# Hand-synchronised Bass kernel: LSTM, linear attention, second LSTM and FFN with residuals, on five engine programs

A Trainium2 kernel in raw Bass, reviewed for correctness before it was run.

## The reference

~~~python
import numpy as np
import jax
import jax.numpy as jnp
def _softmax(x, axis=-1):
    return jax.nn.softmax(x, axis=axis)
def _gelu(x):
    return jax.nn.gelu(x, approximate=True)
def _silu(x):
    return jax.nn.silu(x)
def _sigmoid(x):
    return jax.nn.sigmoid(x)
def _layernorm(x, axis=-1, eps=1e-05):
    m = jnp.mean(x, axis=axis, keepdims=True)
    v = jnp.var(x, axis=axis, keepdims=True)
    return (x - m) / jnp.sqrt(v + eps)
def _scatter_add(tgt, idx, src, axis=0):
    return tgt.at[idx].add(src)
def _segment_sum(src, seg, n):
    return jax.ops.segment_sum(src, seg, n)
kernel_name = 'mk_adaln_attn_ffn_d1_seqx_r8_466056'
def setup_inputs(seed: int=0):
    np.random.seed(seed)
    _w = jnp.asarray
    def _rec_inputs():
        import jax
        import jax.numpy as jnp
        _rk = jax.random.key(seed)
        x = -0.0003929 + 0.9999 * jax.random.normal(jax.random.fold_in(_rk, 1), (16, 128, 128), jnp.float32)
        _lenS = 128 - jax.random.randint(jax.random.fold_in(_rk, 7), (16,), 0, max(1, 128 // 4) + 1, jnp.int32)
        _lenS2 = 128 - jax.random.randint(jax.random.fold_in(_rk, 8), (16,), 0, max(1, 128 // 4) + 1, jnp.int32)
        cond_1024 = 0.00513981 + 1.0024 * jax.random.normal(jax.random.fold_in(_rk, 11), (16, 128), jnp.float32)
        return (x, cond_1024)
    x, cond_1024 = _rec_inputs()
    def _L0_cond_setup():
        import jax, jax.numpy as jnp
        import numpy as np
        D = 128
        H = 128
        key = jax.random.key(seed)
        k1, k2, k3, k4 = jax.random.split(key, 4)
        x = jax.random.normal(k1, (32, 64, D), dtype=jnp.float32)
        h0 = jax.random.normal(k2, (32, H), dtype=jnp.float32)
        Wx = jax.random.normal(k3, (D, 4 * H), dtype=jnp.float32) / jnp.sqrt(float(D))
        Wh = jax.random.normal(k4, (H, 4 * H), dtype=jnp.float32) / jnp.sqrt(float(H))
        b = jnp.zeros((4 * H,), dtype=jnp.float32)
        return {'x': x, 'h0': h0, 'Wx': Wx, 'Wh': Wh, 'b': b}
    _L0_cond_all = _L0_cond_setup()
    _L0_cond_in = {k: v for k, v in _L0_cond_all.items() if k in ('Wx', 'Wh', 'b')}
    del _L0_cond_all
    def _L0_attn_setup():
        import jax, jax.numpy as jnp
        import numpy as np
        import math
        IN_DIM = 128
        LATENT_DIM = 32
        OUT_DIM = 128
        def _kaiming(key, fan_out, fan_in):
            std = math.sqrt(2.0 / fan_in)
            return jax.random.normal(key, (fan_out, fan_in), dtype=jnp.float32) * std
        key = jax.random.key(seed)
        kx, kt, kp, kg = jax.random.split(key, 4)
        x = jax.random.normal(kx, (8, 512, IN_DIM), dtype=jnp.float32)
        W_theta = _kaiming(kt, LATENT_DIM, IN_DIM)
        W_phi = _kaiming(kp, LATENT_DIM, IN_DIM)
        W_g = _kaiming(kg, OUT_DIM, IN_DIM)
        return {'x': x, 'W_theta': W_theta, 'W_phi': W_phi, 'W_g': W_g}
    _L0_attn_all = _L0_attn_setup()
    _L0_attn_in = {k: v for k, v in _L0_attn_all.items() if k in ('W_theta', 'W_phi', 'W_g')}
    del _L0_attn_all
    def _L0_cond2_setup():
        import jax, jax.numpy as jnp
        import numpy as np
        import math
        N, T, D, H = (64, 64, 128, 128)
        key = jax.random.key(seed)
        k1, k2, k3, k4 = jax.random.split(key, 4)
        x = jax.random.normal(k1, (N, T, D), dtype=jnp.float32)
        h0 = jax.random.normal(k2, (N, H), dtype=jnp.float32)
        Wx = jax.random.normal(k3, (D, 4 * H), dtype=jnp.float32) / math.sqrt(D)
        Wh = jax.random.normal(k4, (H, 4 * H), dtype=jnp.float32) / math.sqrt(H)
        b = jnp.zeros((4 * H,), dtype=jnp.float32)
        return {'x': x, 'h0': h0, 'Wx': Wx, 'Wh': Wh, 'b': b}
    _L0_cond2_all = _L0_cond2_setup()
    _L0_cond2_in = {k: v for k, v in _L0_cond2_all.items() if k in ('Wx', 'Wh', 'b')}
    del _L0_cond2_all
    def _L0_ffn_setup():
        import jax, jax.numpy as jnp
        import numpy as np
        HIDDEN = 128
        INTER = 512
        key = jax.random.key(seed)
        k1, k2, k3, k4, k5 = jax.random.split(key, 5)
        hidden_states = jax.random.normal(k1, (4, 256, HIDDEN), dtype=jnp.float32)
        W1 = jax.random.normal(k2, (HIDDEN, INTER), dtype=jnp.float32) * (1.0 / np.sqrt(HIDDEN))
        b1 = jax.random.normal(k3, (INTER,), dtype=jnp.float32) * 0.02
        W2 = jax.random.normal(k4, (INTER, HIDDEN), dtype=jnp.float32) * (1.0 / np.sqrt(INTER))
        b2 = jax.random.normal(k5, (HIDDEN,), dtype=jnp.float32) * 0.02
        return {'hidden_states': hidden_states, 'W1': W1, 'b1': b1, 'W2': W2, 'b2': b2}
    _L0_ffn_all = _L0_ffn_setup()
    _L0_ffn_in = {k: v for k, v in _L0_ffn_all.items() if k in ('W1', 'b1', 'W2', 'b2')}
    del _L0_ffn_all
    return {'x': x, 'cond_1024': cond_1024, 'L0_cond_Wx': _L0_cond_in['Wx'], 'L0_cond_Wh': _L0_cond_in['Wh'], 'L0_cond_b': _L0_cond_in['b'], 'L0_attn_W_theta': _L0_attn_in['W_theta'], 'L0_attn_W_phi': _L0_attn_in['W_phi'], 'L0_attn_W_g': _L0_attn_in['W_g'], 'L0_cond2_Wx': _L0_cond2_in['Wx'], 'L0_cond2_Wh': _L0_cond2_in['Wh'], 'L0_cond2_b': _L0_cond2_in['b'], 'L0_ffn_W1': _L0_ffn_in['W1'], 'L0_ffn_b1': _L0_ffn_in['b1'], 'L0_ffn_W2': _L0_ffn_in['W2'], 'L0_ffn_b2': _L0_ffn_in['b2']}
def reference(x, cond_1024, L0_cond_Wx, L0_cond_Wh, L0_cond_b, L0_attn_W_theta, L0_attn_W_phi, L0_attn_W_g, L0_cond2_Wx, L0_cond2_Wh, L0_cond2_b, L0_ffn_W1, L0_ffn_b1, L0_ffn_W2, L0_ffn_b2):
    import jax
    import jax.numpy as jnp
    def _L0_cond_ref(x, h0, Wx, Wh, b):
        import jax, jax.numpy as jnp
        import numpy as np
        D = 128
        H = 128
        Hdim = h0.shape[1]
        x_proj = jnp.einsum('ntd,df->ntf', x, Wx) + b
        def step(carry, xp_t):
            prev_h, prev_c = carry
            h_bar = xp_t + prev_h @ Wh
            i = jax.nn.sigmoid(h_bar[:, 0:Hdim])
            f = jax.nn.sigmoid(h_bar[:, Hdim:2 * Hdim])
            o = jax.nn.sigmoid(h_bar[:, 2 * Hdim:3 * Hdim])
            g = jnp.tanh(h_bar[:, 3 * Hdim:4 * Hdim])
            next_c = f * prev_c + i * g
            next_h = o * jnp.tanh(next_c)
            return ((next_h, next_c), next_h)
        c0 = jnp.zeros_like(h0)
        xs = jnp.swapaxes(x_proj, 0, 1)
        _, hs = jax.lax.scan(step, (h0, c0), xs)
        return jnp.swapaxes(hs, 0, 1)
    def _L0_attn_ref(x, W_theta, W_phi, W_g):
        import jax, jax.numpy as jnp
        import numpy as np
        import math
        IN_DIM = 128
        LATENT_DIM = 32
        OUT_DIM = 128
        def _kaiming(key, fan_out, fan_in):
            std = math.sqrt(2.0 / fan_in)
            return jax.random.normal(key, (fan_out, fan_in), dtype=jnp.float32) * std
        theta_x = jnp.einsum('bnf,lf->bnl', x, W_theta)
        phi_x = jnp.einsum('bnf,lf->bnl', x, W_phi)
        fun_g_x = jnp.einsum('bnf,of->bno', x, W_g)
        scale = 1.0 / math.sqrt(IN_DIM)
        att = jnp.einsum('bnl,bml->bnm', theta_x, phi_x) * scale
        return jnp.einsum('bnm,bmo->bno', att, fun_g_x)
    def _L0_cond2_ref(x, h0, Wx, Wh, b):
        import jax, jax.numpy as jnp
        import numpy as np
        import math
        N, T, D, H = (64, 64, 128, 128)
        Hdim = h0.shape[1]
        c0 = jnp.zeros_like(h0)
        xW = jnp.einsum('ntd,dk->tnk', x, Wx) + b
        def step(carry, xw_t):
            prev_h, prev_c = carry
            a = xw_t + prev_h @ Wh
            i = jax.nn.sigmoid(a[:, :Hdim])
            f = jax.nn.sigmoid(a[:, Hdim:2 * Hdim])
            o = jax.nn.sigmoid(a[:, 2 * Hdim:3 * Hdim])
            g = jnp.tanh(a[:, 3 * Hdim:])
            next_c = f * prev_c + i * g
            next_h = o * jnp.tanh(next_c)
            return ((next_h, next_c), next_h)
        _, hs = jax.lax.scan(step, (h0, c0), xW)
        return jnp.transpose(hs, (1, 0, 2))
    def _L0_ffn_ref(hidden_states, W1, b1, W2, b2):
        import jax, jax.numpy as jnp
        import numpy as np
        HIDDEN = 128
        INTER = 512
        h = jax.nn.relu(jnp.einsum('bsh,hi->bsi', hidden_states, W1) + b1)
        return jnp.einsum('bsi,ih->bsh', h, W2) + b2
    x = x + _L0_attn_ref(_L0_cond_ref(x, cond_1024, L0_cond_Wx, L0_cond_Wh, L0_cond_b), L0_attn_W_theta, L0_attn_W_phi, L0_attn_W_g)
    x = x + _L0_ffn_ref(_L0_cond2_ref(x, cond_1024, L0_cond2_Wx, L0_cond2_Wh, L0_cond2_b), L0_ffn_W1, L0_ffn_b1, L0_ffn_W2, L0_ffn_b2)
    return x
_drawn_inputs = setup_inputs
def setup_inputs(seed=0):
    import zlib
    import numpy as np
    out = dict(_drawn_inputs(seed))
    spreads = {'L0_cond_b': (0.0, 0.1), 'L0_cond2_b': (0.0, 0.294)}
    factors = {'L0_ffn_b1': 4.233, 'L0_ffn_b2': 2.885}
    for name, (base, spread) in spreads.items():
        noise = np.random.default_rng([zlib.crc32(name.encode()), seed]).standard_normal(out[name].shape)
        drawn = base * np.exp(spread * noise) if base else spread * noise
        out[name] = jnp.asarray(drawn.astype(out[name].dtype))
    for name, factor in factors.items():
        out[name] = (out[name] * factor).astype(out[name].dtype)
    return out
~~~

## The kernel

A first version; none has passed the check yet.

The kernel runs two 128-step LSTM recurrences over 16 sequences in transposed layout (features on partitions), with softmax-free attention between them and a two-layer FFN at the end. Sigmoids become tanh of half the argument, so the state is kept as 2c and 2h and the spare factors are folded into the weights. Input projections for the next 8-step chunk go into the idle one of two PSUM bank pairs while the current chunk steps. In the second recurrence the FFN, residual and store of the previous chunk run in the gaps, paced by counting semaphores.

~~~python
import math
from contextlib import ExitStack
import concourse.bass as bass
from concourse import mybir
def build(nc, x, cond, l1_wx, l1_wh, l1_b, w_theta, w_phi, w_g,
          l2_wx, l2_wh, l2_b, f_w1, f_b1, f_w2, f_b2, out):
    f32 = mybir.dt.float32
    ALU = mybir.AluOpType
    ACT = mybir.ActivationFunctionType
    NB, T, D = x.shape
    H = D
    LAT = w_theta.shape[0]
    P = 128
    CH = P // NB
    NCH = T // CH
    ITER = NCH // 2
    STEPS = 2 * CH
    NJ = f_w1.shape[1] // P
    FILL = 2
    GI, GF, GO, GG = range(4)
    FIG = [GG, GF, GI]
    SC_OUT = 1.0 / math.sqrt(D) / 8.0
    ctx = ExitStack()
    with ctx:
        def sb(name, shape, dt=f32):
            return ctx.enter_context(nc.sbuf_tensor(name, shape, dt))
        def ps(name):
            return ctx.enter_context(nc.psum_tensor(name, [P, 512], f32))
        def sem(name):
            return ctx.enter_context(nc.semaphore(name))
        x_rows = sb("x_rows", [P, NCH, D])
        xT = sb("xT", [P, NCH + 1, P])
        x2T = sb("x2T", [P, NCH + 1, P])
        ident = sb("ident", [P, P])
        ones = sb("ones", [P, P])
        wx = [sb(f"wx{n}", [P, 4 * H]) for n in (1, 2)]
        wh = [sb(f"wh{n}", [P, 4 * H]) for n in (1, 2)]
        bias = [sb(f"bias{n}", [P, 4 * H]) for n in (1, 2)]
        cond_rows = sb("cond_rows", [NB, H])
        h0 = sb("h0", [P, NB])
        wtp = sb("wtp", [P, 2, D])
        wg_rows = sb("wg_rows", [P, D])
        proj = sb("proj", [P, 2, D])
        w1 = sb("w1", [P, NJ * P])
        w2 = sb("w2", [P, NJ, D])
        b1 = sb("b1", [P, NJ])
        b2 = sb("b2", [P, D])
        gates = sb("gates", [P, 2, 4 * NB])
        ogate = sb("ogate", [P, NB])
        prods = sb("prods", [P, 2 * NB])
        tanhc = sb("tanhc", [P, NB])
        ring = sb("ring", [P, STEPS, NB])
        hist = sb("hist", [P, NCH, P])
        hpg = sb("hpg", [P, 2, 2, 2 * D])
        pb = sb("pb", [P, NB, D])
        xin = sb("xin", [P, 2, P])
        xres = sb("xres", [P, 2, P])
        relu = sb("relu", [P, NJ, P])
        y_sb = sb("y_sb", [P, 2, D])
        fig = [ps("fig0"), ps("fig1")]
        ob = [ps("ob0"), ps("ob1")]
        bankU, bankV, bankY, bankW = ps("bankU"), ps("bankV"), ps("bankY"), ps("bankW")
        s_id = sem("s_id")
        s_w1l = sem("s_w1l")
        s_w2l = sem("s_w2l")
        s_x0 = sem("s_x0")
        s_xr = sem("s_xr")
        s_setA = sem("s_setA")
        s_setB = sem("s_setB")
        s_scale = sem("s_scale")
        s_tr = sem("s_tr")
        quad_done = sem("quad_done")
        h0_done = sem("h0_done")
        proj_done = sem("proj_done")
        fig_ready = [sem("fig_ready1"), sem("fig_ready2")]
        o_ready = [sem("o_ready1"), sem("o_ready2")]
        gates_done = [sem("gates_done1"), sem("gates_done2")]
        tanh_done = [sem("tanh_done1"), sem("tanh_done2")]
        prod_done = [sem("prod_done1"), sem("prod_done2")]
        c_ready = [sem("c_ready1"), sem("c_ready2")]
        h_ready = [sem("h_ready1"), sem("h_ready2")]
        hist_saved = [sem("hist_saved0"), sem("hist_saved1")]
        a_mm1 = sem("a_mm1")
        a_cp1 = sem("a_cp1")
        a_mm2 = sem("a_mm2")
        a_cp2 = sem("a_cp2")
        a_mm3 = sem("a_mm3")
        x2_done = sem("x2_done")
        xin_loaded = [sem("xin_loaded0"), sem("xin_loaded1")]
        xres_loaded = [sem("xres_loaded0"), sem("xres_loaded1")]
        xp_done = sem("xp_done")
        u_ready = sem("u_ready")
        relu_done = sem("relu_done")
        y_ready = sem("y_ready")
        y_copied = sem("y_copied")
        y_stored = [sem("y_stored0"), sem("y_stored1")]
        block = ctx.enter_context(nc.Block())
        def gate_cols(g):
            return slice(g * H, (g + 1) * H)
        x_tb = x.rearrange("b (c t) d -> t b c d", t=CH)
        out_tb = out.rearrange("b (c t) d -> c t b d", t=CH)
        @block.sync
        def _(sp):
            sp.dma_start(cond_rows[:], cond).then_inc(s_x0, 16)
            for t in range(CH):
                sp.dma_start(x_rows[NB * t:NB * t + NB, :, :], x_tb[t]).then_inc(s_xr, 16)
            with sp.Fori(0, ITER) as i:
                for half in range(2):
                    sp.wait_ge(h_ready[0], i * STEPS + (CH * (half + 1) + 1))
                    sp.dma_start(hist[:, bass.ds(i * 2 + half, 1), :],
                                 ring[:, CH * half:CH * half + CH, :].rearrange("p t b -> p (t b)").unsqueeze(1)
                                 ).then_inc(hist_saved[half], 16)
            sp.wait_ge(x2_done, NB)
            sp.dma_start(xin[:, 0, :], x2T[:, 0, :]).then_inc(xin_loaded[0], 16)
            sp.wait_ge(s_setB, 2)
            sp.dma_start(xres[:, 1, :], x2T[:, NCH, :]).then_inc(xres_loaded[1], 16)
            sp.sem_inc(y_stored[1], 16)
            def bring(i, half):
                c = i * 2 + half
                sp.wait_ge(y_ready, c)
                sp.dma_start(xres[:, half:half + 1, :], x2T[:, bass.ds(c, 1), :]).then_inc(xres_loaded[half], 16)
                sp.wait_ge(xp_done, c)
                sp.dma_start(xin[:, 1 - half:2 - half, :], x2T[:, bass.ds(c + 1, 1), :]).then_inc(xin_loaded[1 - half], 16)
            def store(c, slot, count):
                sp.wait_ge(y_copied, count)
                sp.dma_start(out_tb[c], y_sb[:, slot, :]).then_inc(y_stored[slot], 16)
            bring(0, 0)
            bring(0, 1)
            store(0, 0, 2)
            with sp.Fori(1, ITER) as i:
                bring(i, 0)
                c1 = sp.snap(i * 2 - 1)
                sp.wait_ge(y_copied, c1 + 2)
                sp.dma_start(out_tb[bass.ds(c1, 1)].rearrange("o t b d -> (o t) b d"), y_sb[:, 1, :]).then_inc(y_stored[1], 16)
                bring(i, 1)
                c2 = sp.snap(i * 2)
                sp.wait_ge(y_copied, c2 + 2)
                sp.dma_start(out_tb[bass.ds(c2, 1)].rearrange("o t b d -> (o t) b d"), y_sb[:, 0, :]).then_inc(y_stored[0], 16)
            store(NCH - 1, 1, NCH + 1)
            for slot in range(2):
                sp.wait_ge(y_stored[slot], 16 * (NCH // 2 + slot))
        @block.gpsimd
        def _(pool):
            nc.gpsimd.memset(ident[:], 0.0).then_inc(s_id, 1)
            pool.wait_ge(s_id, 1)
            nc.gpsimd.affine_select(out=ident[:], in_=ident[:], compare_op=ALU.not_equal, fill=1.0, base=0,
                                    pattern=[[-1, P]], channel_multiplier=1).then_inc(s_id, 1)
            nc.gpsimd.memset(bias[1][:], 0.0).then_inc(s_setA, 1)
            nc.gpsimd.memset(wtp[:], 0.0).then_inc(s_setA, 1)
            pool.wait_ge(s_setA, 2)
            pool.dma_start(bias[1][0:1, :], l2_b.unsqueeze(0)).then_inc(s_w2l, 16)
            pool.dma_start(wtp[0:LAT, 0, :], w_theta).then_inc(s_w2l, 16)
            pool.dma_start(wtp[0:LAT, 1, :], w_phi).then_inc(s_w2l, 16)
            pool.dma_start(wg_rows[:], w_g).then_inc(s_w2l, 16)
            pool.dma_start(wx[1][:], l2_wx).then_inc(s_w2l, 16)
            pool.dma_start(wh[1][:], l2_wh).then_inc(s_w2l, 16)
            pool.dma_start(w1[:], f_w1).then_inc(s_w2l, 16)
            pool.dma_start(w2[:], f_w2.rearrange("(j p) d -> p j d", p=P)).then_inc(s_w2l, 16)
            pool.dma_start(b1[:], f_b1.rearrange("(j p) -> p j", p=P), allow_slow_non_contiguous=True).then_inc(s_w2l, 16)
            pool.dma_start(b2[:], f_b2.unsqueeze(0).broadcast_to([P, D])).then_inc(s_w2l, 16)
            nc.gpsimd.memset(xT[:, NCH, :], 0.0).then_inc(s_setB, 1)
            nc.gpsimd.memset(x2T[:, NCH, :], 0.0).then_inc(s_setB, 1)
            pool.wait_ge(s_w2l, 160)
            for n, src in enumerate((wx[1], wh[1], bias[1])):
                by = 0.5 if n == 1 else 1.0
                nc.gpsimd.tensor_scalar(src[:, 0:3 * H], src[:, 0:3 * H], 0.5 * by, None, ALU.mult).then_inc(s_setB, 1)
                if n == 1:
                    nc.gpsimd.tensor_scalar(src[:, 3 * H:], src[:, 3 * H:], by, None, ALU.mult).then_inc(s_setB, 1)
            nc.gpsimd.tensor_scalar(w1[:], w1[:], 0.5, None, ALU.mult).then_inc(s_setB, 1)
        SETB = 2 + 4 + 1
        @block.tensor
        def _(pe):
            def project_gate(layer, p, g, rhs):
                if g == GO:
                    dst = ob[p][:, 0:P]
                    first = True
                else:
                    k = FIG.index(g)
                    dst = fig[p][:, 0:3 * P].rearrange("p (t g b) -> p t g b", g=3, b=NB)[:, :, k, :]
                    first = k == 0
                r = rhs.rearrange("p (t b) -> p t b", b=NB) if g != GO else rhs
                o = ones[:, :].rearrange("p (t b) -> p t b", b=NB) if g != GO else ones[:, :]
                nc.tensor.matmul(dst, wx[layer][:, gate_cols(g)], r, start=first, stop=False, skip_group_check=True)
                return nc.tensor.matmul(dst, bias[layer][:, gate_cols(g)], o, start=False, stop=False,
                                        skip_group_check=True)
            def step(layer, s, count):
                p, t = s // CH, s % CH
                prev = ring[:, (s - 1) % STEPS, :]
                pe.wait_ge(h_ready[layer], count)
                for k, g in enumerate(FIG):
                    c0 = (3 * t + k) * NB
                    last = nc.tensor.matmul(fig[p][:, c0:c0 + NB], wh[layer][:, gate_cols(g)], prev,
                                            start=False, stop=True, skip_group_check=True)
                last.then_inc(fig_ready[layer], 1)
                nc.tensor.matmul(ob[p][:, NB * t:NB * t + NB], wh[layer][:, gate_cols(GO)], prev,
                                 start=False, stop=True, skip_group_check=True).then_inc(o_ready[layer], 1)
            pe.wait_ge(s_id, 2)
            pe.wait_ge(s_x0, 16)
            nc.tensor.transpose(bankW[:, 0:NB], cond_rows[:], ident[0:NB, 0:NB]).then_inc(s_tr, 1)
            pe.wait_ge(s_xr, 16 * CH)
            for q in range(NCH // 4):
                bank = (bankU, bankV)[q % 2]
                if q >= 2:
                    pe.wait_ge(quad_done, q - 1)
                for c in range(4):
                    last = nc.tensor.transpose(bank[:, c * P:c * P + P], x_rows[:, 4 * q + c, :], ident[:])
                last.then_inc(s_tr, 1)
            pe.wait_ge(quad_done, 1)
            pe.wait_ge(s_scale, 6)
            for g in FIG + [GO]:
                project_gate(0, 0, g, xT[:, 0, :])
            pe.wait_ge(quad_done, NCH // 4)
            pe.wait_ge(h0_done, 1)
            pe.wait_ge(s_setB, 1)
            with pe.Fori(0, ITER) as i:
                for s in range(STEPS):
                    p, t = s // CH, s % CH
                    step(0, s, i * STEPS + (s + 1))
                    if t < 4:
                        g = (FIG + [GO])[t]
                        rhs = xT[:, bass.ds(i * 2 + (p + 1), 1), :].rearrange("p c n -> p (c n)")
                        project_gate(0, 1 - p, g, rhs)
                    else:
                        for _ in range(FILL):
                            nc.tensor.matmul(bankW[:, 0:P], ones[:], ident[:], start=True, stop=True)
            pe.wait_ge(s_w2l, 160)
            nc.tensor.matmul(bankU[:, 0:P], wtp[:, 1, :], wtp[:, 0, :], start=True, stop=True).then_inc(s_tr, 1)
            nc.tensor.transpose(bankV[:, 0:P], wg_rows[:], ident[:]).then_inc(s_tr, 1)
            pe.wait_ge(proj_done, 2)
            for half in range(2):
                pe.wait_ge(hist_saved[half], 16 * ITER)
            hist_b = hist[:].rearrange("p c (t b) -> p b (c t)", b=NB)
            mm1 = [bankU, bankV]
            for pair in range(NB // 2):
                if pair >= 2:
                    pe.wait_ge(a_cp1, pair - 1)
                for k in range(2):
                    last = nc.tensor.matmul(mm1[pair % 2][:, 256 * k:256 * k + 256], hist_b[:, 2 * pair + k, :],
                                            proj[:].rearrange("p a n -> p (a n)"), start=True, stop=True)
                last.then_inc(a_mm1, 1)
                if pair >= 1:
                    q = pair - 1
                    pe.wait_ge(a_cp1, q + 1)
                    if q >= 2:
                        pe.wait_ge(a_cp2, q - 1)
                    for k in range(2):
                        last = nc.tensor.matmul((bankY, bankW)[q % 2][:, P * k:P * k + P], hpg[:, q % 2, k, 0:D],
                                                hpg[:, q % 2, k, D:2 * D], start=True, stop=True)
                    last.then_inc(a_mm2, 1)
            q = NB // 2 - 1
            pe.wait_ge(a_cp1, q + 1)
            pe.wait_ge(a_cp2, q - 1)
            for k in range(2):
                last = nc.tensor.matmul((bankY, bankW)[q % 2][:, P * k:P * k + P], hpg[:, q % 2, k, 0:D],
                                        hpg[:, q % 2, k, D:2 * D], start=True, stop=True)
            last.then_inc(a_mm2, 1)
            for b in range(NB):
                pe.wait_ge(a_cp2, b // 2 + 1)
                if b >= 2:
                    pe.wait_ge(x2_done, b - 1)
                nc.tensor.matmul((bankU, bankV)[b % 2][:, 0:P], pb[:, b, :], hist_b[:, b, :],
                                 start=True, stop=True).then_inc(a_mm3, 1)
            pe.wait_ge(s_setB, SETB)
            pe.wait_ge(xin_loaded[0], 16)
            for g in FIG + [GO]:
                last = project_gate(1, 0, g, xin[:, 0, :])
            last.then_inc(xp_done, 1)
            def ffn_up(half, j):
                return nc.tensor.matmul((bankU, bankV)[j // 2][:, P * (j % 2):P * (j % 2) + P],
                                        w1[:, j * P:j * P + P],
                                        ring[:, CH * half:CH * half + CH, :].rearrange("p t b -> p (t b)"),
                                        start=True, stop=True)
            def ffn_down(j):
                return nc.tensor.matmul(bankY[:, 0:D], relu[:, j, :], w2[:, j, :], start=False, stop=(j == NJ - 1))
            def residual(half):
                return nc.tensor.matmul(bankY[:, 0:D], xres[:, half, :], ident[:], start=True, stop=False)
            with pe.Fori(0, ITER) as i:
                for s in range(STEPS):
                    p, t = s // CH, s % CH
                    step(1, s, i * STEPS + (s + 1))
                    c = i * 2 + p
                    if t == 0:
                        for j in range(2):
                            last = ffn_up(1 - p, j)
                        last.then_inc(u_ready, 1)
                    if t == 1:
                        for j in range(2, 4):
                            last = ffn_up(1 - p, j)
                        last.then_inc(u_ready, 1)
                    if t == 2:
                        pe.wait_ge(xres_loaded[1 - p], i * 16 + 16)
                        pe.wait_ge(y_copied, c)
                        residual(1 - p)
                    if t == 3:
                        pe.wait_ge(relu_done, c * 4 + 2)
                        ffn_down(0)
                        ffn_down(1)
                    if t == 4:
                        pe.wait_ge(relu_done, c * 4 + 4)
                        ffn_down(2)
                        ffn_down(3).then_inc(y_ready, 1)
                    if t == 5:
                        pe.wait_ge(xin_loaded[1 - p], i * 16 + 16 * (p + 1))
                        project_gate(1, 1 - p, FIG[0], xin[:, 1 - p, :])
                    if t == 6:
                        project_gate(1, 1 - p, FIG[1], xin[:, 1 - p, :])
                    if t == 7:
                        project_gate(1, 1 - p, FIG[2], xin[:, 1 - p, :])
                        project_gate(1, 1 - p, GO, xin[:, 1 - p, :]).then_inc(xp_done, 1)
            pe.wait_ge(h_ready[1], T + 1)
            for j in range(4):
                last = ffn_up(1, j)
                if j % 2:
                    last.then_inc(u_ready, 1)
            pe.wait_ge(xres_loaded[1], 16 * (ITER + 1))
            pe.wait_ge(y_copied, NCH)
            residual(1)
            for j in range(4):
                if j % 2 == 0:
                    pe.wait_ge(relu_done, 4 * NCH + 2 + j)
                last = ffn_down(j)
            last.then_inc(y_ready, 1)
        @block.scalar
        def _(act):
            act.dma_start(wx[0][:], l1_wx).then_inc(s_w1l, 16)
            act.dma_start(wh[0][:], l1_wh).then_inc(s_w1l, 16)
            act.wait_ge(s_scale, 1)
            act.dma_start(bias[0][0:1, :], l1_b.unsqueeze(0)).then_inc(s_w1l, 16)
            act.wait_ge(s_id, 2)
            nc.scalar.activation(tanhc[:, 0:1], ident[:, 0:1], ACT.Tanh)
            act.wait_ge(s_tr, 1)
            nc.scalar.mul(h0[:], bankW[:, 0:NB], 2.0).then_inc(h0_done, 1)
            def step(layer, s, n):
                p, t = s // CH, s % CH
                n1 = n + 1
                act.wait_ge(fig_ready[layer], n1)
                nc.scalar.activation(gates[:, s % 2, NB:4 * NB], fig[p][:, 3 * NB * t:3 * NB * (t + 1)],
                                     ACT.Tanh).then_inc(gates_done[layer], 1)
                act.wait_ge(o_ready[layer], n1)
                nc.scalar.activation(ogate[:], ob[p][:, NB * t:NB * t + NB], ACT.Tanh).then_inc(tanh_done[layer], 1)
                act.wait_ge(c_ready[layer], n1)
                nc.scalar.activation(tanhc[:], gates[:, (s + 1) % 2, 0:NB], ACT.Tanh,
                                     scale=0.5).then_inc(tanh_done[layer], 1)
            with act.Fori(0, ITER) as i:
                for s in range(STEPS):
                    step(0, s, i * STEPS + s)
            act.wait_ge(s_tr, 2 + NCH // 4)
            nc.scalar.mul(proj[:, 0, :], bankU[:, 0:P], SC_OUT).then_inc(proj_done, 1)
            act.wait_ge(s_tr, 3 + NCH // 4)
            nc.scalar.copy(proj[:, 1, :], bankV[:, 0:P]).then_inc(proj_done, 1)
            for pair in range(NB // 2):
                act.wait_ge(a_mm1, pair + 1)
                if pair >= 2:
                    act.wait_ge(a_mm2, pair - 1)
                nc.scalar.copy(hpg[:, pair % 2, :, :].rearrange("p a n -> p (a n)"),
                               (bankU, bankV)[pair % 2][:, :]).then_inc(a_cp1, 1)
            with act.Fori(0, ITER) as i:
                for s in range(STEPS):
                    step(1, s, i * STEPS + s)
        @block.vector
        def _(dve):
            nc.vector.memset(bias[0][:], 0.0).then_inc(s_scale, 1)
            nc.vector.memset(ones[:], 1.0).then_inc(s_scale, 1)
            nc.vector.memset(gates[:, 0, 0:NB], 0.0)
            dve.wait_ge(s_w1l, 48)
            for n, src in enumerate((wx[0], wh[0], bias[0])):
                by = 0.5 if n == 1 else 1.0
                nc.vector.tensor_scalar(src[:, 0:3 * H], src[:, 0:3 * H], 0.5 * by, None, ALU.mult).then_inc(s_scale, 1)
                if n == 1:
                    nc.vector.tensor_scalar(src[:, 3 * H:], src[:, 3 * H:], by, None, ALU.mult).then_inc(s_scale, 1)
            dve.wait_ge(h0_done, 1)
            nc.vector.tensor_copy(ring[:, STEPS - 1, :], h0[:]).then_inc(h_ready[0], 1)
            for q in range(NCH // 4):
                dve.wait_ge(s_tr, 2 + q)
                nc.vector.tensor_copy(xT[:, 4 * q:4 * q + 4, :].rearrange("p c n -> p (c n)"),
                                      (bankU, bankV)[q % 2][:, :]).then_inc(quad_done, 1)
            def step(layer, s, n, extra_wait=None):
                p = s % 2
                n1 = n + 1
                dve.wait_ge(gates_done[layer], n1)
                nc.vector.scalar_tensor_tensor(out=prods[:], in0=gates[:, p, 2 * NB:4 * NB], scalar=1.0,
                                               in1=gates[:, p, 0:2 * NB], op0=ALU.add,
                                               op1=ALU.mult).then_inc(prod_done[layer], 1)
                dve.wait_ge(prod_done[layer], n1)
                nc.vector.scalar_tensor_tensor(out=gates[:, 1 - p, 0:NB], in0=prods[:, 0:NB], scalar=0.5,
                                               in1=prods[:, NB:2 * NB], op0=ALU.mult,
                                               op1=ALU.add).then_inc(c_ready[layer], 1)
                if extra_wait:
                    dve.wait_ge(*extra_wait)
                dve.wait_ge(tanh_done[layer], n * 2 + 2)
                nc.vector.scalar_tensor_tensor(out=ring[:, s, :], in0=ogate[:], scalar=1.0, in1=tanhc[:],
                                               op0=ALU.add, op1=ALU.mult).then_inc(h_ready[layer], 1)
            with dve.Fori(0, ITER) as i:
                for s in range(STEPS):
                    step(0, s, i * STEPS + s, (hist_saved[s // CH], i * 16) if s % CH == 0 else None)
            dve.wait_ge(hist_saved[1], 16 * ITER)
            nc.vector.tensor_copy(ring[:, STEPS - 1, :], h0[:]).then_inc(h_ready[1], 1)
            nc.vector.memset(gates[:, 0, 0:NB], 0.0)
            for pair in range(NB // 2):
                dve.wait_ge(a_mm2, pair + 1)
                nc.vector.tensor_copy(pb[:, 2 * pair:2 * pair + 2, :].rearrange("p a n -> p (a n)"),
                                      (bankY, bankW)[pair % 2][:, 0:2 * P]).then_inc(a_cp2, 1)
            xb = xT[:, 0:NCH, :].rearrange("p c (t b) -> p b (c t)", b=NB)
            x2b = x2T[:, 0:NCH, :].rearrange("p c (t b) -> p b (c t)", b=NB)
            for b in range(NB):
                dve.wait_ge(a_mm3, b + 1)
                nc.vector.tensor_tensor(out=x2b[:, b, :], in0=(bankU, bankV)[b % 2][:, 0:P], in1=xb[:, b, :],
                                        op=ALU.add).then_inc(x2_done, 1)
            dve.wait_ge(s_setB, SETB)
            def relu_block(j):
                nc.vector.tensor_scalar(relu[:, j, :], (bankU, bankV)[j // 2][:, P * (j % 2):P * (j % 2) + P],
                                        b1[:, j:j + 1], 0.0, ALU.add, ALU.max).then_inc(relu_done, 1)
            with dve.Fori(0, ITER) as i:
                for s in range(STEPS):
                    p, t = s // CH, s % CH
                    step(1, s, i * STEPS + s)
                    c = i * 2 + p
                    if t == 0:
                        dve.wait_ge(u_ready, c * 2 + 1)
                        relu_block(0)
                    if t == 1:
                        relu_block(1)
                        dve.wait_ge(u_ready, c * 2 + 2)
                        relu_block(2)
                    if t == 2:
                        relu_block(3)
                    if t == 5:
                        dve.wait_ge(y_stored[1 - p], i * 16)
                        dve.wait_ge(y_ready, c + 1)
                        nc.vector.tensor_tensor(out=y_sb[:, 1 - p, :], in0=bankY[:, 0:D], in1=b2[:],
                                                op=ALU.add).then_inc(y_copied, 1)
            for j in range(4):
                if j % 2 == 0:
                    dve.wait_ge(u_ready, 2 * NCH + 1 + j // 2)
                relu_block(j)
            dve.wait_ge(y_stored[1], 16 * ITER)
            dve.wait_ge(y_ready, NCH + 1)
            nc.vector.tensor_tensor(out=y_sb[:, 1, :], in0=bankY[:, 0:D], in1=b2[:], op=ALU.add).then_inc(y_copied, 1)
_INS = ['x', 'cond_1024', 'L0_cond_Wx', 'L0_cond_Wh', 'L0_cond_b', 'L0_attn_W_theta', 'L0_attn_W_phi', 'L0_attn_W_g',
        'L0_cond2_Wx', 'L0_cond2_Wh', 'L0_cond2_b', 'L0_ffn_W1', 'L0_ffn_b1', 'L0_ffn_W2', 'L0_ffn_b2']
def kernel(**inputs):
    import numpy as _np
    import concourse.bacc as _bacc
    from concourse import mybir as _mybir
    from concourse.bass_utils import run_bass_kernel_spmd as _run
    nc = _bacc.Bacc("TRN2", target_bir_lowering=False, num_devices=1)
    arrays, args = {}, []
    for name in _INS:
        a = _np.ascontiguousarray(inputs[name])
        arrays[f"in_{name}_dram"] = a
        args.append(nc.dram_tensor(f"in_{name}_dram", a.shape, _mybir.dt.from_np(a.dtype), kind="ExternalInput").ap())
    x = inputs['x']
    out = nc.dram_tensor("out_0_dram", tuple(x.shape), _mybir.dt.float32, kind="ExternalOutput").ap()
    build(nc, *args, out)
    r = _run(nc, [arrays], core_ids=[0])
    return r.results[0]["out_0_dram"]
~~~

## The check

The check is the build for the chip, then a run in the instruction-level simulator with its race detector on. The run must end, and the outputs must be finite and agree with the reference within bounds. The ways it can end:

A. it passes
B. a data race: two accesses to the same memory (SBUF, PSUM or DRAM) that nothing orders, a PSUM bank conflict among them
C. a semaphore race: a wait that different increments can meet, or an increment or clear that is not ordered with a wait and can change what the wait sees
D. deadlock or hang: instructions wait on each other for ever, whether the build finds the cycle, the simulator stops, or the run times out
E. NaN or inf turns up in an output or on the way
F. wrong values: finite, but they differ from the reference by more than the check allows
G. a read of memory that was never written or still holds another tile's data, or an access out of bounds
H. the build refuses the kernel: no space, an operand or instruction that the hardware rules do not allow, or a check of the builder such as low-precision accumulation
I. the chip stops the program with an error

## The review, before the run

Sizes: NB=16, CH=8, NCH=16, ITER=8, STEPS=16. The eight PSUM tensors take exactly eight banks. SBUF use is about 75 KiB per partition.

**Recurrence step.** PE waits `h_ready[layer]` at 16i+s+1, with one increment from the h0 copy and one per step. ACT reads `fig[p]` after `fig_ready` and `ob[p]` after `o_ready`. In that window PE writes only `ob[p]` (before `o_ready`), `fig[1-p]`, `ob[1-p]` and the U/V/Y/W banks, so no bank is shared. DVE waits on its own `prod_done` before reading `prods`. The new cell state is read one step later, behind `tanh_done` at 2n+2, which ACT reaches only after `c_ready`. `ogate`, `tanhc` and `gates` are rewritten only after the previous `h_ready`. Safe.

**Written bits.** `first = k == 0` clears the bits of the whole `fig` bank. The other two gates then overwrite with `start=False`, and the bias and recurrent matmuls accumulate. The bank being cleared was last read in the previous step, which `h_ready` covers. `ob` has its own start. Safe.

**Ring and hist.** The copy of each half waits for 16i+9 or 16i+17. DVE waits `hist_saved[half]` ≥ 16i before reusing that half, so one DMA per semaphore is in flight. Layer 2 starts only after PE has seen 128 on both.

**Setup counts.** `s_scale` reaches 2+1+2+1=6. `s_w2l` gets ten DMAs, 160. `s_setB` reaches 2+4+1=7. `s_tr` gives 1, then 5, then 6 and 7 for the two projections. Every unordered group of DMAs is waited on at its full total.

**Attention.** Banks U/V are reused behind `a_cp1` ≥ pair-1, Y/W behind `a_cp2` ≥ q-1, and `hpg` slots behind `a_mm2` ≥ pair-1. The last matmuls wait on `x2_done` ≥ b-1. The grouping `(c t)` merges because 128 = 8·16. Three factors of 2h give 8, which `SC_OUT` divides out.

**Layer 2 feeds.** `xres_loaded[1]` starts at 16 from the zero chunk, so 16i+16 at p=0 means chunk 2i-1 is present. The tail wants 16·9, which initial plus eight loads supply. `xin_loaded[0]` needs 16i+32 at p=1: the initial load plus i+1 more. Reuse is guarded by `y_ready` ≥ c and `xp_done` ≥ c, both after the old slot's last read. Index c+1 reaches 16, inside NCH+1.

**FFN.** `u_ready` reaches 2c+2 and `relu_done` 4c+4; the tails use 33/34 and 66/68. bankY is restarted only after `y_copied` ≥ c. Chunk 0 does a dummy pass over old but written ring data and never stores it.

**Stores.** Chunk k is stored at `y_copied` ≥ k+2. `y_stored[1]` is primed by `sp.sem_inc(y_stored[1], 16)`, so 16i at p=0 covers the store of chunk 2i-3. The final waits, 128 and 144, match. SP's in-order sequence never waits for an event that depends on a later SP instruction.

**Uninitialised reads.** The unused rows of `wtp` and `bias`, the extra chunk of `xT` and `x2T`, and the initial cell state are all zeroed. The two unsignalled `gates` memsets precede signalled DVE instructions on the chain to their reader.

**Numerics.** All data is fp32. `wh` gets 0.25/0.5, `wx` and `bias` 0.5/1, `w1` 0.5. These agree with 2h and the half-angle tanh.

**Least trust.** The output store pairs a DRAM view of [8,16,128] with `y_sb[:, slot, :]` of [128,128]. The (t b) dims cannot merge on the DRAM side, so the builder must accept different shapes or split the partition dim. The Trainium skill's page "DMA: Bandwidth & Descriptors" bases the engine count on a divisor of both sides' slowest dims, so unequal splits exist in the instruction. It also warns that an SBUF pattern stepping partitions in a later dim mis-addresses. The flat order (t·16+b) is right if each side keeps its own pattern. The second doubt is priming a DMA semaphore with an engine increment; the same page asks for zero at first DMA use, though the count stays unambiguous here.

Chances: A 58%, B 9%, C 6%, D 4%, E 1%, F 6%, G 3%, H 12%, I 1%.

Forecast: A.

## The result

The version passed the check.

## Why

The run above shows only that this version passes as a whole. No earlier try and no run with a part left out is shown, so the slips below are traced from the code and not run.

**Written bits in the gate banks.** Three gates share one `fig` bank, and only the first clears it: `first = k == 0`, with `FIG + [GO]` as the order. The second and third gate find clear bits and overwrite. The bias matmul and the recurrent matmuls then accumulate. The PSUM page of the Trainium skill says a starting matmul clears the bits of the whole bank in the quadrants it writes. A start on each gate would therefore have dropped the earlier gates' projections at the recurrent matmul, giving finite wrong values.

**Clearing a bank that was just read.** In layer 1, trip step t=0 projects into `fig[1 - p]`, which ScalarE read one step earlier. `pe.wait_ge(h_ready[layer], count)` comes first. That `h_ready` follows `tanh_done`, which follows the read. Projecting before `step` would have removed this order.

**U, V and Y between attention and FFN.** The tensor engine itself waits only for `x2_done` up to 14, while the last additions raise it to 16. The rest of the order is indirect: `sp.wait_ge(x2_done, NB)` precedes the first `xin` load, and `pe.wait_ge(xin_loaded[0], 16)` precedes layer 2 and its first `ffn_up`. For bankY, the wait `a_cp2` ≥ 8 at b=15 covers the last copy. Loading `xin` on a smaller count would have exposed the `x2T` read, and on a count of 14 or less the reuse of bankU too. The first write to bankV, at t=1, also follows `h_ready[1]` ≥ 2, which VectorE raises after all its additions.

**FFN banks within the loop.** bankU is rewritten at the next half's t=0. The waits `relu_done` ≥ 4c+2 and 4c+4 come before that. `relu` is rewritten only after VectorE's wait `y_ready` ≥ c+1, so after `ffn_down(3)`. bankY is restarted only at `y_copied` ≥ c.

**Double buffers through DMA.**
- Slot 0 of `xin` holds chunk 2i+2 after the initial load and i+1 more, which is 16i+32, as `i * 16 + 16 * (p + 1)` asks at p=1.
- Slot 1 of `xres` holds chunk 2i-1 after the zero load and i more, which is 16i+16.
- Slot 1 of `y_sb` is free once chunk 2i-3 is stored: 16 from `sp.sem_inc(y_stored[1], 16)` plus 16(i-1), which is 16i. Without that increment, the p=0 wait at i=1 would need the store of chunk 1, which itself waits for `y_copied` ≥ 3, a later copy: VectorE would wait for ever.

**The one-chunk overrun.** Index c+1 reaches 16. `xT` and `x2T` have NCH+1 chunks, and the last is zeroed, with `s_setB` ordering its readers. The first FFN pass works on layer-1 ring data (with h0 already in the last ring slot) and the zero `xres`. Its row block goes to `y_sb` slot 1 and is overwritten before any store of that slot.

**Scales.** The ring holds 2h and the cell slot 2c. `wh` carries 0.25 and 0.5, `w1` carries 0.5, `tanhc` uses `scale=0.5`, and the attention's three factors of two meet `/ 8.0`. Missing one would give finite wrong values.

**The output store.** `out_tb[c]` is [8,16,128] and `y_sb[:, slot, :]` is [128,128]. The pass shows that the build accepted this and that rows landed in (t, b) order. It does not show how the two patterns were matched inside the builder.

## On a chip

The DMA page of the Trainium skill asks that a DMA semaphore be zero at its first DMA use, while `sp.sem_inc(y_stored[1], 16)` primes it first; the simulator pass does not show how a chip takes this. By the code, the two `gates` memsets carry no semaphore of their own and lean on later signalled VectorE work, and how fast the kernel runs is not shown.

## The review in hindsight

The forecast was right. What carried it was counting each semaphore to its end: "`y_stored[1]` is primed by `sp.sem_inc(y_stored[1], 16)`, so 16i at p=0 covers the store of chunk 2i-3", together with the check that SP never waits on work behind a later SP instruction. The written-bits paragraph also closed one source of finite wrong values.

There is one real gap. The attention paragraph ends at "The last matmuls wait on `x2_done` ≥ b-1", which says nothing of the order between the last two additions and the first FFN writes to U and V. The order exists, through `sp.wait_ge(x2_done, NB)` and `xin_loaded[0]`, but the review did not state it. A smaller slip: the cleared `fig` bank "was last read in the previous step" holds for layer 1 only; in layer 2 the projection starts at t=5, with more room.

The output store, named as least trusted, proved acceptable to the build.

## What to carry to other kernels

When one engine's direct waits stop short of the last reader of a PSUM bank, look for the order through a third engine before calling it a race or safe. For double buffers filled by DMA, write the count at the wait as initial value plus 16 per load and compare it with the exact chunk needed, at both halves, the first trip and the tail; check also that no two loads on one semaphore are in flight together unless the wait asks for their full total, since a smaller count does not tell which has landed. When several accumulation groups are open at once in one bank and quadrant, check that they use disjoint columns and that only the first one issued there starts it, since the start clears the bits of the whole bank in the quadrants it writes.
